# A change to a kernel

A Trainium2 kernel in raw Bass. Each change is traced through the code before it is run; then its result is given, and at the end why.

## The kernel

This version passes the check below.

~~~python
from contextlib import ExitStack
import concourse.bass as bass
from concourse import mybir
F32 = mybir.dt.float32
I32 = mybir.dt.int32
U32 = mybir.dt.uint32
ALU = mybir.AluOpType
ACT = mybir.ActivationFunctionType
P = 128
Q = 32
QUADS = P // Q
SLOTS = 32
GROUP = 4
BANKS = 2
PASSES = ((0, 16), (16, 28))
def chunks(g0, g1):
    return (g1 - g0) // QUADS
def pair_place(f, g):
    chunk0 = 0
    for g0, g1 in PASSES:
        if g < g1:
            return SLOTS * ((g - g0) // chunks(g0, g1)) + f, chunk0 + (g - g0) % chunks(g0, g1)
        chunk0 += chunks(g0, g1)
def dlrm_tower(nc, dense, ids, tables, w1_dense, w1_pairs, w2, vectors, out):
    B, D = dense.shape
    F = len(tables) + 1
    TILES = B // P
    N1, N2 = w1_dense.shape[2], w2.shape[2]
    C1, C2 = N1 // P, N2 // P
    FIRST, SECOND = PASSES
    CF, CS = chunks(*FIRST), chunks(*SECOND)
    WIDE = QUADS * (FIRST[1] - FIRST[0])
    GROUPS = [range(k, min(k + GROUP, F)) for k in range(0, F, GROUP)]
    NG = len(GROUPS)
    UNITS = 4
    UQ = Q // UNITS
    FIRST_GROUPS = FIRST[1] // GROUP
    LAST = TILES - 1
    assert C1 == 4 and C2 == 2 and D == P and NG == 7
    with ExitStack() as ctx:
        def sb(name, shape, dt=F32):
            return ctx.enter_context(nc.sbuf_tensor(name, shape, dt))
        def ps(name, shape):
            return ctx.enter_context(nc.psum_tensor(name, shape, F32))
        def sem(name):
            return ctx.enter_context(nc.semaphore(name))
        ids_sb = sb("ids_sb", [P, TILES, F - 1], I32)
        dense_sb = sb("dense_sb", [P, TILES, D])
        rows = sb("rows", [P, TILES, F - 1, D])
        cols = sb("cols", [P, TILES, P, SLOTS])
        pairs = sb("pairs", [P, TILES, CF + CS, P])
        identity = sb("identity", [P, P])
        w1d = sb("w1d", [P, 2, N1])
        w1ds = sb("w1ds", [P, N1])
        w1p = sb("w1p", [P, CF + CS, N1])
        w2s = sb("w2s", [P, C1, N2])
        vec = sb("vec", [P, C1 + C2 + C2])
        h1 = sb("h1", [P, C1, P])
        h2 = sb("h2", [P, C2, P])
        y = sb("y", [1, B])
        b1, b2, w3 = vec[:, 0:C1], vec[:, C1:C1 + C2], vec[:, C1 + C2:C1 + 2 * C2]
        y_tiles = y[:, :].rearrange("o (q k t) -> o t k q", k=QUADS, t=TILES)
        turned = ps("turned", [P, BANKS, GROUP, P])
        gram = ps("gram", [P, Q * WIDE])
        layer_ps = ps("layer_ps", [P, 2, 4 * P])
        h1_ps = [layer_ps[:, n // 2, n % 2 * P:(n % 2 + 1) * P] for n in range(C1)]
        h2_ps = [layer_ps[:, m, 2 * P:3 * P] for m in range(C2)]
        y_ps = layer_ps[0:1, 0, 3 * P:4 * P]
        ids_landed = sem("ids_landed")
        dense_landed = sem("dense_landed")
        gathered = [[sem(f"gathered{t}_{k}") for k in range(NG)] for t in range(TILES)]
        w1d_landed = sem("w1d_landed")
        w1p_landed = sem("w1p_landed")
        w2_landed = sem("w2_landed")
        vec_landed = sem("vec_landed")
        identity_zeroed = sem("identity_zeroed")
        identity_ready = sem("identity_ready")
        cols_zeroed = sem("cols_zeroed")
        w1d_summed = sem("w1d_summed")
        group_turned = [sem(f"group_turned{b}") for b in range(BANKS)]
        group_copied = [sem(f"group_copied{b}") for b in range(BANKS)]
        unit_done = sem("unit_done")
        unit_moved = [sem(f"unit_moved_{e}") for e in ("act", "dve")]
        first_done = sem("first_done")
        first_moved = [sem(f"first_moved_{e}") for e in ("act", "dve")]
        second_done = [sem(f"second_done_half{h}") for h in range(2)]
        second_moved = [sem(f"second_moved_{e}") for e in ("act", "dve")]
        h1_done = [sem(f"h1_done_{e}") for e in ("act", "dve")]
        h1_relued = [sem(f"h1_relued_{e}") for e in ("act", "dve")]
        h2_done = [sem(f"h2_done_{e}") for e in ("act", "dve")]
        h2_relued = [sem(f"h2_relued_{e}") for e in ("act", "dve")]
        y_done = sem("y_done")
        y_copied = sem("y_copied")
        y_stored = sem("y_stored")
        def bank(t, k):
            return (t * NG + k) % BANKS
        def uses(t, k, b):
            return (t * NG + k + BANKS - 1 - b) // BANKS
        block = ctx.enter_context(nc.Block())
        @block.sync
        def _(sp):
            sp.dma_start(ids_sb[:], ids.rearrange("(p t) f -> p t f", t=TILES)).then_inc(ids_landed, 16)
            sp.dma_start(dense_sb[:], dense.rearrange("(p t) d -> p t d", t=TILES)).then_inc(dense_landed, 16)
            sp.wait_ge(y_copied, TILES)
            sp.dma_start(out.rearrange("b o -> o b"), y[:]).then_inc(y_stored, 16)
            sp.wait_ge(y_stored, 16)
        @block.gpsimd
        def _(pool):
            pool.memset(identity[:], 0.0).then_inc(identity_zeroed, 1)
            pool.wait_ge(identity_zeroed, 1)
            pool.affine_select(out=identity[:], in_=identity[:], compare_op=ALU.not_equal, fill=1.0, base=0,
                               pattern=[[-1, P]], channel_multiplier=1).then_inc(identity_ready, 1)
            pool.wait_ge(ids_landed, 16)
            for t in range(TILES):
                for k in range(NG):
                    for f in GROUPS[k]:
                        if f > 0:
                            pool.indirect_dma_start(
                                rows[:, t, f - 1, :], None, tables[f - 1], bass.IndirectOffsetOnAxis(
                                    ap=ids_sb[:, t, f - 1:f].bitcast(U32), axis=0)
                            ).then_inc(gathered[t][k], 16)
        @block.tensor
        def _(pe):
            def transposes(t, k):
                b = bank(t, k)
                if t == 0 and k == 0:
                    pe.wait_ge(dense_landed, 16)
                pe.wait_ge(gathered[t][k], 16 * (len(GROUPS[k]) - (k == 0)))
                if uses(t, k, b) > 0:
                    pe.wait_ge(group_copied[b], uses(t, k, b))
                for n, f in enumerate(GROUPS[k]):
                    row = dense_sb[:, t, :] if f == 0 else rows[:, t, f - 1, :]
                    last = pe.transpose(turned[:, b, n, :], row, identity[:])
                last.then_inc(group_turned[b], 1)
            def wait_for_cols(t, groups):
                for b in range(BANKS):
                    pe.wait_ge(group_copied[b], uses(t, groups, b))
            def gram_of(t, q, slot, g0, g1):
                four = cols[:, t, QUADS * q:QUADS * (q + 1), :]
                return pe.matmul(gram[:, slot:slot + QUADS * (g1 - g0)], four.rearrange("d k f -> d (k f)"),
                                 four[:, :, g0:g1], start=True, stop=True)
            def gram_units(t, u0, u1):
                for u in range(u0, u1):
                    if UNITS * t + u >= 2:
                        for moved in unit_moved:
                            pe.wait_ge(moved, UNITS * t + u - 1)
                    for q in range(u * UQ, (u + 1) * UQ):
                        last = gram_of(t, q, q % (2 * UQ) * P, 0, SECOND[1])
                    last.then_inc(unit_done, 1)
            def gram_first(t):
                wait_for_cols(t, FIRST_GROUPS)
                for moved in unit_moved:
                    pe.wait_ge(moved, UNITS * t)
                for q in range(Q):
                    last = gram_of(t, q, q * WIDE, *FIRST)
                last.then_inc(first_done, 1)
            def gram_second(t):
                wait_for_cols(t, NG)
                for moved in first_moved:
                    pe.wait_ge(moved, 1)
                for half in range(2):
                    for q in range(half * Q // 2, (half + 1) * Q // 2):
                        last = gram_of(t, q, q * WIDE, SECOND[1] - FIRST[1], SECOND[1])
                    last.then_inc(second_done[half], 1)
            def layer1(n, weights, rhs, start=False, stop=False):
                return pe.matmul(h1_ps[n], weights[:, n * P:(n + 1) * P], rhs,
                                 start=start and n % 2 == 0, stop=stop, skip_group_check=True)
            def layer1_dense(t):
                pe.wait_ge(w1d_summed, 1)
                if t > 0:
                    pe.wait_ge(y_copied, t)
                for n in range(C1):
                    layer1(n, w1ds, cols[:, t, :, 0].rearrange("d (q k) -> d k q", k=QUADS), start=True)
            def layer1_pairs(t, c0, c1):
                pe.wait_ge(w1p_landed, 16)
                for c in range(c0, c1):
                    for n in range(C1):
                        last = layer1(n, w1p[:, c, :], pairs[:, t, c, :], stop=(c == CF + CS - 1))
                        if c == CF + CS - 1 and n % 2 == 1:
                            last.then_inc(h1_done[n // 2], 1)
            def layer2(t):
                pe.wait_ge(w2_landed, 16)
                for m in range(C2):
                    for n in range(C1):
                        if m == 0 and n % 2 == 0:
                            pe.wait_ge(h1_relued[n // 2], t + 1)
                        last = pe.matmul(h2_ps[m], w2s[:, n, m * P:(m + 1) * P], h1[:, n, :],
                                         start=(n == 0), stop=(n == C1 - 1))
                    last.then_inc(h2_done[m], 1)
            def layer3(t):
                pe.wait_ge(vec_landed, 16)
                for m in range(C2):
                    pe.wait_ge(h2_relued[m], t + 1)
                    last = pe.matmul(y_ps, w3[:, m:m + 1], h2[:, m, :], start=(m == 0), stop=(m == C2 - 1))
                last.then_inc(y_done, 1)
            pe.wait_ge(identity_ready, 1)
            for t in range(TILES):
                for k in range(NG):
                    s = t - 1
                    if s >= 0 and k == 0:
                        wait_for_cols(s, NG)
                        gram_units(s, 0, 2)
                    if s >= 0 and k == 1:
                        gram_units(s, 2, 4)
                        layer1_dense(s)
                    if s >= 0 and k == 2:
                        for moved in unit_moved:
                            pe.wait_ge(moved, UNITS * (s + 1))
                        layer1_pairs(s, 0, CF)
                    if s >= 0 and k == 3:
                        layer1_pairs(s, CF, CF + CS)
                    if s >= 0 and k == 4:
                        layer2(s)
                    if t == LAST and k == 4:
                        gram_first(t)
                    if s >= 0 and k == 5:
                        layer3(s)
                    transposes(t, k)
            gram_second(LAST)
            layer1_dense(LAST)
            layer1_pairs(LAST, 0, CF)
            for moved in second_moved:
                pe.wait_ge(moved, 1)
            layer1_pairs(LAST, CF, CF + CS)
            layer2(LAST)
            layer3(LAST)
        def copy_group(eng, copy, t, k):
            b = bank(t, k)
            eng.wait_ge(group_turned[b], uses(t, k, b) + 1)
            f0, n = GROUPS[k][0], len(GROUPS[k])
            copy(cols[:, t, :, f0:f0 + n].rearrange("d b f -> d f b"),
                 turned[:, b, 0:n, :]).then_inc(group_copied[b], 1)
        def move(copy, t, e, q0, q1, products, g0, g1, c0):
            n = chunks(g0, g1)
            for quad in (2 * e, 2 * e + 1):
                for j in range(QUADS):
                    last = copy(pairs[Q * j:Q * (j + 1), t, c0:c0 + n, Q * quad + q0:Q * quad + q1],
                                products[Q * quad:Q * (quad + 1), :, quad, n * j:n * (j + 1)]
                                .rearrange("f q c -> f c q"))
            return last
        def move_units(eng, copy, t, e, u0, u1):
            for u in range(u0, u1):
                eng.wait_ge(unit_done, UNITS * t + u + 1)
                unit = gram[:, u % 2 * UQ * P:(u % 2 + 1) * UQ * P].rearrange("f (q n) -> f q n", n=P)
                unit = unit[:, :, 0:QUADS * SECOND[1]].rearrange("f q (k g) -> f q k g", k=QUADS)
                q0, q1 = u * UQ, (u + 1) * UQ
                move(copy, t, e, q0, q1, unit[:, :, :, 0:FIRST[1]], *FIRST, 0)
                move(copy, t, e, q0, q1, unit[:, :, :, FIRST[1]:SECOND[1]], *SECOND, CF).then_inc(unit_moved[e], 1)
        def move_first(eng, copy, t, e):
            eng.wait_ge(first_done, 1)
            products = gram[:, :].rearrange("f (q k g) -> f q k g", k=QUADS, g=FIRST[1])
            move(copy, t, e, 0, Q, products, *FIRST, 0).then_inc(first_moved[e], 1)
        def move_second(eng, copy, t, e):
            products = gram[:, :].rearrange("f (q k g) -> f q k g", k=QUADS, g=FIRST[1])
            products = products[:, :, :, FIRST[1] - (SECOND[1] - SECOND[0]):]
            for half in range(2):
                eng.wait_ge(second_done[half], 1)
                q0, q1 = half * Q // 2, (half + 1) * Q // 2
                last = move(copy, t, e, q0, q1, products[:, q0:q1], *SECOND, CF)
            last.then_inc(second_moved[e], 1)
        @block.scalar
        def _(act):
            def relu_h1(t):
                act.wait_ge(h1_done[0], t + 1)
                for n in range(2):
                    last = act.activation(h1[:, n, :], h1_ps[n], ACT.Relu, bias=b1[:, n:n + 1])
                last.then_inc(h1_relued[0], 1)
            def relu_h2(t):
                act.wait_ge(h2_done[0], t + 1)
                act.activation(h2[:, 0, :], h2_ps[0], ACT.Relu, bias=b2[:, 0:1]).then_inc(h2_relued[0], 1)
            act.wait_ge(ids_landed, 16)
            act.dma_start(w1d[:], w1_dense).then_inc(w1d_landed, 16)
            act.dma_start(w1p[:], w1_pairs).then_inc(w1p_landed, 16)
            act.dma_start(vec[:], vectors).then_inc(vec_landed, 16)
            act.dma_start(w2s[:], w2).then_inc(w2_landed, 16)
            act.wait_ge(vec_landed, 16)
            act.wait_ge(cols_zeroed, 1)
            for t in range(TILES):
                for k in range(NG):
                    s = t - 1
                    if s >= 0 and k == 0:
                        move_units(act, act.copy, s, 0, 0, 2)
                    if s >= 0 and k == 1:
                        move_units(act, act.copy, s, 0, 2, 4)
                    if s >= 0 and k == 4:
                        relu_h1(s)
                        relu_h2(s)
                    if t == LAST and k == 4:
                        move_first(act, act.copy, t, 0)
                    if bank(t, k) == 0:
                        copy_group(act, act.copy, t, k)
            move_second(act, act.copy, LAST, 0)
            relu_h1(LAST)
            relu_h2(LAST)
        @block.vector
        def _(dve):
            def relu_h1(t):
                dve.wait_ge(h1_done[1], t + 1)
                for n in range(2, C1):
                    last = dve.tensor_scalar(h1[:, n, :], h1_ps[n], b1[:, n:n + 1], 0.0, ALU.add, ALU.max)
                last.then_inc(h1_relued[1], 1)
            def relu_h2(t):
                dve.wait_ge(h2_done[1], t + 1)
                dve.tensor_scalar(h2[:, 1, :], h2_ps[1], b2[:, 1:2], 0.0, ALU.add, ALU.max).then_inc(h2_relued[1], 1)
            def copy_y(t):
                dve.wait_ge(y_done, t + 1)
                dve.tensor_copy(y_tiles[:, t, :, :],
                                y_ps.rearrange("o (k q) -> o k q", k=QUADS)).then_inc(y_copied, 1)
            for t in range(LAST):
                dve.memset(cols[:, t, :, F:SLOTS], 0.0)
            dve.memset(cols[:, LAST, :, FIRST[1]:SLOTS], 0.0).then_inc(cols_zeroed, 1)
            dve.wait_ge(w1d_landed, 16)
            dve.tensor_tensor(w1ds[:], w1d[:, 0, :], w1d[:, 1, :], ALU.add).then_inc(w1d_summed, 1)
            dve.wait_ge(vec_landed, 16)
            dve.wait_ge(cols_zeroed, 1)
            for t in range(TILES):
                for k in range(NG):
                    s = t - 1
                    if s >= 0 and k == 0:
                        move_units(dve, dve.tensor_copy, s, 1, 0, 2)
                    if s >= 0 and k == 1:
                        move_units(dve, dve.tensor_copy, s, 1, 2, 4)
                    if s >= 0 and k == 4:
                        relu_h1(s)
                        relu_h2(s)
                    if t == LAST and k == 4:
                        move_first(dve, dve.tensor_copy, t, 1)
                    if s >= 0 and k == 5:
                        copy_y(s)
                    if bank(t, k) == 1:
                        copy_group(dve, dve.tensor_copy, t, k)
            move_second(dve, dve.tensor_copy, LAST, 1)
            relu_h1(LAST)
            relu_h2(LAST)
            copy_y(LAST)
def kernel(**inputs):
    import numpy as np
    import concourse.bacc as bacc
    from concourse.bass_utils import run_bass_kernel_spmd
    a = {k: np.ascontiguousarray(v) for k, v in inputs.items()}
    dense, ids = a["r_dense_features"], a["ids"]
    tables = [a[f"tbl_{n}"] for n in range(ids.shape[1])]
    w1, w2, w3 = a["W_top1"], a["W_top2"], a["W_top3"]
    D, F, N1 = dense.shape[1], len(tables) + 1, w1.shape[1]
    w1_dense = np.ascontiguousarray(np.stack([w1[:D], w1[-D:]], axis=1))
    w1_pairs = np.zeros((P, sum(chunks(*p) for p in PASSES), N1), w1.dtype)
    row = D
    for f in range(F):
        for g in range(f + 1, F):
            w1_pairs[pair_place(f, g)] = w1[row]
            row += 1
    arrays = {
        "dense": dense, "ids": ids,
        **{f"table{n}": t for n, t in enumerate(tables)},
        "w1_dense": w1_dense, "w1_pairs": w1_pairs,
        "w2": np.ascontiguousarray(w2.reshape(N1 // P, P, -1).transpose(1, 0, 2)),
        "vectors": np.concatenate([v.reshape(-1, P).T for v in (a["b_top1"], a["b_top2"], w3)], axis=1),
    }
    nc = bacc.Bacc("TRN2", target_bir_lowering=False, num_devices=1)
    ap = {k: nc.dram_tensor(k, v.shape, mybir.dt.from_np(v.dtype), kind="ExternalInput").ap()
          for k, v in arrays.items()}
    out = nc.dram_tensor("out", (dense.shape[0], 1), F32, kind="ExternalOutput").ap()
    dlrm_tower(nc, ap["dense"], ap["ids"], [ap[f"table{n}"] for n in range(len(tables))],
               ap["w1_dense"], ap["w1_pairs"], ap["w2"], ap["vectors"], out)
    arrays = {k: np.ascontiguousarray(v) for k, v in arrays.items()}
    return run_bass_kernel_spmd(nc, [arrays], core_ids=[0]).results[0]["out"]
~~~

## The check

Each version is built for the chip and then run in the instruction-level simulator with its race detector on. The run must end, and the outputs must be finite and agree with the reference within bounds. A version can fail by a data race, a semaphore race, a deadlock, NaN or inf, wrong values, a read of memory that it has not written, or a refusal by the build. The simulator fills memory that was never written with NaN and refuses most reads of bytes that still belong to an earlier tile.

## Change 1, to the kernel above

~~~diff
--- before.py
+++ after.py
@@ -2,6 +2,8 @@
 import concourse.bass as bass
 from concourse import mybir
 F32 = mybir.dt.float32
+BF16 = mybir.dt.bfloat16
+F16 = mybir.dt.float16
 I32 = mybir.dt.int32
 U32 = mybir.dt.uint32
 ALU = mybir.AluOpType
@@ -11,6 +13,8 @@
 QUADS = P // Q
 SLOTS = 32
 GROUP = 4
+RESIDENT = 4
+PARTS = 3
 BANKS = 2
 PASSES = ((0, 16), (16, 28))
 def chunks(g0, g1):
@@ -21,22 +25,25 @@
         if g < g1:
             return SLOTS * ((g - g0) // chunks(g0, g1)) + f, chunk0 + (g - g0) % chunks(g0, g1)
         chunk0 += chunks(g0, g1)
-def dlrm_tower(nc, dense, ids, tables, w1_dense, w1_pairs, w2, vectors, out):
+def dlrm_tower(nc, dense, ids, small, tables, w1_dense, w1_pairs, w2, vectors, out):
     B, D = dense.shape
-    F = len(tables) + 1
+    F = len(small) + 1 + len(tables)
     TILES = B // P
     N1, N2 = w1_dense.shape[2], w2.shape[2]
     C1, C2 = N1 // P, N2 // P
     FIRST, SECOND = PASSES
     CF, CS = chunks(*FIRST), chunks(*SECOND)
     WIDE = QUADS * (FIRST[1] - FIRST[0])
-    GROUPS = [range(k, min(k + GROUP, F)) for k in range(0, F, GROUP)]
+    GROUPS = [range(g, min(g + GROUP, F)) for g in range(RESIDENT, F, GROUP)]
     NG = len(GROUPS)
     UNITS = 4
     UQ = Q // UNITS
-    FIRST_GROUPS = FIRST[1] // GROUP
+    FIRST_GROUPS = -(-(FIRST[1] - RESIDENT) // GROUP)
     LAST = TILES - 1
-    assert C1 == 4 and C2 == 2 and D == P and NG == 7
+    V = small[0].shape[0]
+    VP = next(p for p in range(P, 0, -1) if V % p == 0)
+    VC = V // VP
+    assert C1 == 4 and C2 == 2 and D == P and NG >= 6 and TILES * P == 512 and V <= 2048
     with ExitStack() as ctx:
         def sb(name, shape, dt=F32):
             return ctx.enter_context(nc.sbuf_tensor(name, shape, dt))
@@ -46,10 +53,19 @@
             return ctx.enter_context(nc.semaphore(name))
         ids_sb = sb("ids_sb", [P, TILES, F - 1], I32)
         dense_sb = sb("dense_sb", [P, TILES, D])
-        rows = sb("rows", [P, TILES, F - 1, D])
+        rows = sb("rows", [P, TILES, len(tables), D])
         cols = sb("cols", [P, TILES, P, SLOTS])
-        pairs = sb("pairs", [P, TILES, CF + CS, P])
+        pairs = sb("pairs", [P, 2, CF + CS, P])
         identity = sb("identity", [P, P])
+        table = sb("table", [VP, RESIDENT, VC, D])
+        residue = sb("residue", [VP, VC, D])
+        parts = sb("parts", [VP, 2, PARTS, VC, D], BF16)
+        onehot = sb("onehot", [VP, 2, VC, TILES * P], BF16)
+        small_ids = sb("small_ids", [P, TILES, RESIDENT], F16)
+        all_ids = sb("all_ids", [VP, 2, TILES * P], F16)
+        identity16 = sb("identity16", [P, P], F16)
+        row_index = sb("row_index", [VP, VC], I32)
+        row_number = sb("row_number", [VP, VC])
         w1d = sb("w1d", [P, 2, N1])
         w1ds = sb("w1ds", [P, N1])
         w1p = sb("w1p", [P, CF + CS, N1])
@@ -63,11 +79,26 @@
         turned = ps("turned", [P, BANKS, GROUP, P])
         gram = ps("gram", [P, Q * WIDE])
         layer_ps = ps("layer_ps", [P, 2, 4 * P])
+        ids_ps = [gram[0:VP, j * TILES * P:(j + 1) * TILES * P] for j in range(2)]
+        found_ps = [gram[:, (2 + j) * TILES * P:(3 + j) * TILES * P] for j in range(2)]
         h1_ps = [layer_ps[:, n // 2, n % 2 * P:(n % 2 + 1) * P] for n in range(C1)]
         h2_ps = [layer_ps[:, m, 2 * P:3 * P] for m in range(C2)]
         y_ps = layer_ps[0:1, 0, 3 * P:4 * P]
         ids_landed = sem("ids_landed")
         dense_landed = sem("dense_landed")
+        table_landed = [sem(f"table_landed{j}") for j in range(RESIDENT)]
+        row_index_ready = sem("row_index_ready")
+        lookup_ready = sem("lookup_ready")
+        row_number_ready = sem("row_number_ready")
+        ids_spread = sem("ids_spread")
+        ids_copied = sem("ids_copied")
+        onehot_ready = sem("onehot_ready")
+        high_ready = sem("high_ready")
+        residue_ready = sem("residue_ready")
+        middle_ready = sem("middle_ready")
+        low_ready = sem("low_ready")
+        found = sem("found")
+        found_copied = sem("found_copied")
         gathered = [[sem(f"gathered{t}_{k}") for k in range(NG)] for t in range(TILES)]
         w1d_landed = sem("w1d_landed")
         w1p_landed = sem("w1p_landed")
@@ -101,6 +132,12 @@
         def _(sp):
             sp.dma_start(ids_sb[:], ids.rearrange("(p t) f -> p t f", t=TILES)).then_inc(ids_landed, 16)
             sp.dma_start(dense_sb[:], dense.rearrange("(p t) d -> p t d", t=TILES)).then_inc(dense_landed, 16)
+            for j in range(RESIDENT):
+                sp.dma_start(table[:, j], small[j].rearrange("(p c) d -> p c d", c=VC)).then_inc(table_landed[j], 16)
+            sp.dma_start(w1d[:], w1_dense).then_inc(w1d_landed, 16)
+            sp.dma_start(vec[:], vectors).then_inc(vec_landed, 16)
+            sp.dma_start(w1p[:], w1_pairs).then_inc(w1p_landed, 16)
+            sp.dma_start(w2s[:], w2).then_inc(w2_landed, 16)
             sp.wait_ge(y_copied, TILES)
             sp.dma_start(out.rearrange("b o -> o b"), y[:]).then_inc(y_stored, 16)
             sp.wait_ge(y_stored, 16)
@@ -110,13 +147,15 @@
             pool.wait_ge(identity_zeroed, 1)
             pool.affine_select(out=identity[:], in_=identity[:], compare_op=ALU.not_equal, fill=1.0, base=0,
                                pattern=[[-1, P]], channel_multiplier=1).then_inc(identity_ready, 1)
+            pool.iota(row_index[:], pattern=[[1, VC]], base=0, channel_multiplier=VC).then_inc(row_index_ready, 1)
             pool.wait_ge(ids_landed, 16)
             for t in range(TILES):
                 for k in range(NG):
                     for f in GROUPS[k]:
-                        if f > 0:
+                        n = f - RESIDENT - 1
+                        if n >= 0:
                             pool.indirect_dma_start(
-                                rows[:, t, f - 1, :], None, tables[f - 1], bass.IndirectOffsetOnAxis(
+                                rows[:, t, n, :], None, tables[n], bass.IndirectOffsetOnAxis(
                                     ap=ids_sb[:, t, f - 1:f].bitcast(U32), axis=0)
                             ).then_inc(gathered[t][k], 16)
         @block.tensor
@@ -129,9 +168,29 @@
                 if uses(t, k, b) > 0:
                     pe.wait_ge(group_copied[b], uses(t, k, b))
                 for n, f in enumerate(GROUPS[k]):
-                    row = dense_sb[:, t, :] if f == 0 else rows[:, t, f - 1, :]
+                    row = dense_sb[:, t, :] if f == RESIDENT else rows[:, t, f - RESIDENT - 1, :]
                     last = pe.transpose(turned[:, b, n, :], row, identity[:])
                 last.then_inc(group_turned[b], 1)
+            def spread_ids(j):
+                if j == 0:
+                    pe.wait_ge(lookup_ready, 1)
+                if j >= 2:
+                    pe.wait_ge(ids_copied, j - 1)
+                for t in range(TILES):
+                    last = pe.matmul(ids_ps[j % 2][:, t * P:(t + 1) * P],
+                                     small_ids[:, t, j:j + 1].to_broadcast([P, VP]), identity16[:],
+                                     start=True, stop=True)
+                last.then_inc(ids_spread, 1)
+            def look_up(j):
+                pe.wait_ge(onehot_ready, j + 1)
+                if j >= 2:
+                    pe.wait_ge(found_copied, j - 1)
+                for part, ready in enumerate((high_ready, middle_ready, low_ready)):
+                    pe.wait_ge(ready, j + 1)
+                    for c in range(VC):
+                        last = pe.matmul(found_ps[j % 2], parts[:, j % 2, part, c, :], onehot[:, j % 2, c, :],
+                                         start=(part == 0 and c == 0), stop=(part == PARTS - 1 and c == VC - 1))
+                last.then_inc(found, 1)
             def wait_for_cols(t, groups):
                 for b in range(BANKS):
                     pe.wait_ge(group_copied[b], uses(t, groups, b))
@@ -170,12 +229,12 @@
                 if t > 0:
                     pe.wait_ge(y_copied, t)
                 for n in range(C1):
-                    layer1(n, w1ds, cols[:, t, :, 0].rearrange("d (q k) -> d k q", k=QUADS), start=True)
+                    layer1(n, w1ds, cols[:, t, :, RESIDENT].rearrange("d (q k) -> d k q", k=QUADS), start=True)
             def layer1_pairs(t, c0, c1):
                 pe.wait_ge(w1p_landed, 16)
                 for c in range(c0, c1):
                     for n in range(C1):
-                        last = layer1(n, w1p[:, c, :], pairs[:, t, c, :], stop=(c == CF + CS - 1))
+                        last = layer1(n, w1p[:, c, :], pairs[:, t % 2, c, :], stop=(c == CF + CS - 1))
                         if c == CF + CS - 1 and n % 2 == 1:
                             last.then_inc(h1_done[n // 2], 1)
             def layer2(t):
@@ -193,11 +252,19 @@
                     pe.wait_ge(h2_relued[m], t + 1)
                     last = pe.matmul(y_ps, w3[:, m:m + 1], h2[:, m, :], start=(m == 0), stop=(m == C2 - 1))
                 last.then_inc(y_done, 1)
+            spread_ids(0)
+            spread_ids(1)
+            pe.wait_ge(cols_zeroed, 1)
             pe.wait_ge(identity_ready, 1)
             for t in range(TILES):
                 for k in range(NG):
+                    if t == 0 and k < RESIDENT:
+                        look_up(k)
+                        if k + 2 < RESIDENT:
+                            spread_ids(k + 2)
                     s = t - 1
                     if s >= 0 and k == 0:
+                        pe.wait_ge(found_copied, RESIDENT)
                         wait_for_cols(s, NG)
                         gram_units(s, 0, 2)
                     if s >= 0 and k == 1:
@@ -234,7 +301,7 @@
             n = chunks(g0, g1)
             for quad in (2 * e, 2 * e + 1):
                 for j in range(QUADS):
-                    last = copy(pairs[Q * j:Q * (j + 1), t, c0:c0 + n, Q * quad + q0:Q * quad + q1],
+                    last = copy(pairs[Q * j:Q * (j + 1), t % 2, c0:c0 + n, Q * quad + q0:Q * quad + q1],
                                 products[Q * quad:Q * (quad + 1), :, quad, n * j:n * (j + 1)]
                                 .rearrange("f q c -> f c q"))
             return last
@@ -261,6 +328,7 @@
         @block.scalar
         def _(act):
             def relu_h1(t):
+                act.wait_ge(vec_landed, 16)
                 act.wait_ge(h1_done[0], t + 1)
                 for n in range(2):
                     last = act.activation(h1[:, n, :], h1_ps[n], ACT.Relu, bias=b1[:, n:n + 1])
@@ -268,15 +336,32 @@
             def relu_h2(t):
                 act.wait_ge(h2_done[0], t + 1)
                 act.activation(h2[:, 0, :], h2_ps[0], ACT.Relu, bias=b2[:, 0:1]).then_inc(h2_relued[0], 1)
-            act.wait_ge(ids_landed, 16)
-            act.dma_start(w1d[:], w1_dense).then_inc(w1d_landed, 16)
-            act.dma_start(w1p[:], w1_pairs).then_inc(w1p_landed, 16)
-            act.dma_start(vec[:], vectors).then_inc(vec_landed, 16)
-            act.dma_start(w2s[:], w2).then_inc(w2_landed, 16)
-            act.wait_ge(vec_landed, 16)
-            act.wait_ge(cols_zeroed, 1)
+            def copy_ids(j):
+                act.wait_ge(ids_spread, j + 1)
+                if j >= 2:
+                    act.wait_ge(onehot_ready, j - 1)
+                act.copy(all_ids[:, j % 2, :], ids_ps[j % 2]).then_inc(ids_copied, 1)
+            def split_table(j):
+                act.wait_ge(table_landed[j], 16)
+                if j >= 2:
+                    act.wait_ge(found, j - 1)
+                act.copy(parts[:, j % 2, 0], table[:, j]).then_inc(high_ready, 1)
+                act.wait_ge(residue_ready, j + 1)
+                act.copy(parts[:, j % 2, 1], residue[:]).then_inc(middle_ready, 1)
+            def copy_found(j):
+                act.wait_ge(found, j + 1)
+                act.copy(cols[:, :, :, j].rearrange("d t b -> d (t b)"), found_ps[j % 2]).then_inc(found_copied, 1)
+            copy_ids(0)
+            split_table(0)
+            copy_ids(1)
             for t in range(TILES):
                 for k in range(NG):
+                    if t == 0 and k < RESIDENT:
+                        if k + 1 < RESIDENT:
+                            split_table(k + 1)
+                        if k + 2 < RESIDENT:
+                            copy_ids(k + 2)
+                        copy_found(k)
                     s = t - 1
                     if s >= 0 and k == 0:
                         move_units(act, act.copy, s, 0, 0, 2)
@@ -295,6 +380,7 @@
         @block.vector
         def _(dve):
             def relu_h1(t):
+                dve.wait_ge(vec_landed, 16)
                 dve.wait_ge(h1_done[1], t + 1)
                 for n in range(2, C1):
                     last = dve.tensor_scalar(h1[:, n, :], h1_ps[n], b1[:, n:n + 1], 0.0, ALU.add, ALU.max)
@@ -306,15 +392,40 @@
                 dve.wait_ge(y_done, t + 1)
                 dve.tensor_copy(y_tiles[:, t, :, :],
                                 y_ps.rearrange("o (k q) -> o k q", k=QUADS)).then_inc(y_copied, 1)
+            def one_hot(j):
+                dve.wait_ge(ids_copied, j + 1)
+                if j >= 2:
+                    dve.wait_ge(found, j - 1)
+                for c in range(VC):
+                    last = dve.tensor_scalar(onehot[:, j % 2, c, :], all_ids[:, j % 2, :], row_number[:, c:c + 1],
+                                             None, ALU.is_equal)
+                last.then_inc(onehot_ready, 1)
+            def split_table(j):
+                dve.wait_ge(high_ready, j + 1)
+                dve.tensor_tensor(residue[:], table[:, j], parts[:, j % 2, 0], ALU.subtract).then_inc(residue_ready, 1)
+                dve.wait_ge(middle_ready, j + 1)
+                dve.tensor_tensor(parts[:, j % 2, 2], residue[:], parts[:, j % 2, 1],
+                                  ALU.subtract).then_inc(low_ready, 1)
+            dve.wait_ge(identity_ready, 1)
+            dve.tensor_copy(identity16[:], identity[:])
+            dve.wait_ge(ids_landed, 16)
+            dve.tensor_copy(small_ids[:], ids_sb[:, :, 0:RESIDENT]).then_inc(lookup_ready, 1)
+            dve.wait_ge(row_index_ready, 1)
+            dve.tensor_copy(row_number[:], row_index[:]).then_inc(row_number_ready, 1)
+            dve.wait_ge(row_number_ready, 1)
+            one_hot(0)
+            split_table(0)
             for t in range(LAST):
                 dve.memset(cols[:, t, :, F:SLOTS], 0.0)
-            dve.memset(cols[:, LAST, :, FIRST[1]:SLOTS], 0.0).then_inc(cols_zeroed, 1)
-            dve.wait_ge(w1d_landed, 16)
-            dve.tensor_tensor(w1ds[:], w1d[:, 0, :], w1d[:, 1, :], ALU.add).then_inc(w1d_summed, 1)
-            dve.wait_ge(vec_landed, 16)
-            dve.wait_ge(cols_zeroed, 1)
+            dve.memset(cols[:, LAST, :, RESIDENT + FIRST_GROUPS * GROUP:SLOTS], 0.0).then_inc(cols_zeroed, 1)
             for t in range(TILES):
                 for k in range(NG):
+                    if t == 0 and k + 1 < RESIDENT:
+                        one_hot(k + 1)
+                        split_table(k + 1)
+                    if t == 0 and k == RESIDENT:
+                        dve.wait_ge(w1d_landed, 16)
+                        dve.tensor_tensor(w1ds[:], w1d[:, 0, :], w1d[:, 1, :], ALU.add).then_inc(w1d_summed, 1)
                     s = t - 1
                     if s >= 0 and k == 0:
                         move_units(dve, dve.tensor_copy, s, 1, 0, 2)
@@ -342,16 +453,21 @@
     tables = [a[f"tbl_{n}"] for n in range(ids.shape[1])]
     w1, w2, w3 = a["W_top1"], a["W_top2"], a["W_top3"]
     D, F, N1 = dense.shape[1], len(tables) + 1, w1.shape[1]
+    small_rows = min(len(t) for t in tables)
+    small = [n for n, t in enumerate(tables) if len(t) == small_rows][:RESIDENT]
+    order = small + [n for n in range(len(tables)) if n not in small]
+    slot = {n: s + (s >= len(small)) for s, n in enumerate(order)}
+    slot_of = [len(small)] + [slot[n] for n in range(len(tables))]
     w1_dense = np.ascontiguousarray(np.stack([w1[:D], w1[-D:]], axis=1))
     w1_pairs = np.zeros((P, sum(chunks(*p) for p in PASSES), N1), w1.dtype)
     row = D
     for f in range(F):
         for g in range(f + 1, F):
-            w1_pairs[pair_place(f, g)] = w1[row]
+            w1_pairs[pair_place(*sorted((slot_of[f], slot_of[g])))] = w1[row]
             row += 1
     arrays = {
-        "dense": dense, "ids": ids,
-        **{f"table{n}": t for n, t in enumerate(tables)},
+        "dense": dense, "ids": ids[:, order],
+        **{f"table{s}": tables[n] for s, n in enumerate(order)},
         "w1_dense": w1_dense, "w1_pairs": w1_pairs,
         "w2": np.ascontiguousarray(w2.reshape(N1 // P, P, -1).transpose(1, 0, 2)),
         "vectors": np.concatenate([v.reshape(-1, P).T for v in (a["b_top1"], a["b_top2"], w3)], axis=1),
@@ -360,7 +476,8 @@
     ap = {k: nc.dram_tensor(k, v.shape, mybir.dt.from_np(v.dtype), kind="ExternalInput").ap()
           for k, v in arrays.items()}
     out = nc.dram_tensor("out", (dense.shape[0], 1), F32, kind="ExternalOutput").ap()
-    dlrm_tower(nc, ap["dense"], ap["ids"], [ap[f"table{n}"] for n in range(len(tables))],
+    dlrm_tower(nc, ap["dense"], ap["ids"], [ap[f"table{s}"] for s in range(len(small))],
+               [ap[f"table{s}"] for s in range(len(small), len(order))],
                ap["w1_dense"], ap["w1_pairs"], ap["w2"], ap["vectors"], out)
     arrays = {k: np.ascontiguousarray(v) for k, v in arrays.items()}
     return run_bass_kernel_spmd(nc, [arrays], core_ids=[0]).results[0]["out"]
~~~

### Trace

1. Hunks in order.
- New constants BF16, F16, RESIDENT=4, PARTS=3.
- New argument `small`; F counts small tables, dense and gathered tables.
- GROUPS starts at slot 4; FIRST_GROUPS = 3; V, VP, VC; the assert gives TILES=4, V<=2048, NG>=6.
- `rows` shrinks, `pairs` gets two slots; new SBUF tensors `table`, `residue`, `parts`, `onehot`, `small_ids`, `all_ids`, `identity16`, `row_index`, `row_number`.
- `ids_ps` and `found_ps` alias `gram`; new semaphores.
- SP issues the table and weight DMAs.
- Pool: `iota`, new gather indices.
- PE: `spread_ids`, `look_up`, dense at slot 4, `pairs[t % 2]`, waits on `cols_zeroed` and `found_copied`.
- `move` writes `pairs[t % 2]`.
- ACT: `copy_ids`, `split_table`, `copy_found`; its DMAs and its waits on `ids_landed`, `cols_zeroed` go; `vec_landed` moves into `relu_h1`.
- DVE: `one_hot`, `split_table`, casts, new memset range, `w1ds` sum moved, its wait on `cols_zeroed` removed.
- Host: feature slots reordered.

2. Sizes. The old NG==7 gives F in 25..28, and NG>=6 holds with 21..24 grouped features, so NG=6, which still covers k=5 for `layer3`. With NG even, bank(t,k)=k%2 and uses(t,k,b)=(6t+k+1-b)//2, the count of earlier groups on bank b. For t=1,k=0,b=0 this is 3 (k=0,2,4), as required. `wait_for_cols(t,3)` covers slots 4..15, giving 0..15 with the resident slots. V is not printed.

3. SBUF space per partition, for F=27: ids 416, dense 2048, rows 4·22·512=45056, cols 65536, pairs 7168, identity 512, w1d 4096, w1ds 2048, w1p 14336, w2s 4096, h1 2048, h2 1024, y 2048, all_ids 2048, small items under 500: about 153 KB. Each unit of VC adds table 2048, residue 512, parts 1536, onehot 2048, about 6.1 KB. For V=1000 (VP=125, VC=8) that is about 202,200 bytes against roughly 212,992 usable. V=2000 would give VC=16 and overflow. The input shapes are left out, so the total cannot be closed. The old kernel held `rows` at 53 KB and `pairs` at 14 KB, and both shrink.

4. PSUM aliasing. `gram` has 32·64=2048 columns, four banks: `ids_ps[0]`, `ids_ps[1]`, `found_ps[0]`, `found_ps[1]` each fill one. `spread_ids(2)` rewrites bank 0 after `ids_copied >= 1`; `spread_ids(3)` after `>= 2`. `look_up(2)` waits `found_copied >= 1`. The four `start=True` matmuls into one bank accumulate nothing, and the Trainium skill, PSUM, says such a flag clears bits, not data. Is the first gram write safe? It follows `pe.wait_ge(found_copied, RESIDENT)`; ACT's `copy_ids(3)` is covered too, since `look_up(3)` waited `onehot_ready >= 4`, which waited `ids_copied >= 4`. All four banks are free by then.

5. Progress. PE: spread0, spread1, wait `cols_zeroed`. DVE raises it after `one_hot(0)` and `split_table(0)`, which need `ids_copied 1`, `high_ready 1`, `middle_ready 1`. ACT does `copy_ids(0)`, then `split_table(0)`, needing `table_landed[0]` and `residue_ready 1`. Met.
- k=0: ACT `split_table(1)` pairs with DVE `split_table(1)`, after `one_hot(1)` (needs `copy_ids(1)`, done). `copy_ids(2)` needs spread2, issued after `look_up(0)`. Then `copy_found(0)`, `copy_group(0,0)`.
- k=1: ACT `split_table(2)` needs found 1 and `residue_ready 3`; DVE `one_hot(2)` needs `ids_copied 3` and found 1, both met. `look_up(1)` is ready, spread3 follows, `copy_ids(3)` needs `onehot_ready 2`.
- k=2: `look_up(2)` needs counts of 3, met at k=1. ACT `split_table(3)` needs DVE past `copy_group(0,1)`, which needs transposes(0,1), issued before `look_up(2)`.
- k=3: `look_up(3)` needs counts of 4. No cycle appears.

6. `residue` has one buffer. DVE writes it for j+1 after its own `parts[..., 2]` op for j read it. ACT's read for j is covered by `dve.wait_ge(middle_ready, j + 1)` earlier on DVE. Is the DVE read for j ordered before the DVE write for j+1? `low_ready` is waited on only by PE. For j+1>=2, `one_hot` waits `found >= j`, which covers `low_ready j`, that is split j-1, not split j. So this write-after-read rests on DVE's queue alone, with VC `one_hot` ops in between. The Trainium skill, VectorE, warns about same-engine read-after-write; the PSUM page calls the VectorE queue strict FIFO. Here the read is in the earlier instruction and the write in a later one, several instructions on. How the detector treats that is not printed, so this stays a possible fault.

7. Same-engine reads after writes. The low op reads `residue` after `middle_ready`, which ACT raises after waiting `residue_ready`, raised on completion of the write. `row_number` has its own wait. `identity16` and the earlier `one_hot` ops are signalled by a later op on the same FIFO queue (`lookup_ready`, `onehot_ready`). ACT reads `table` after `table_landed[j]`; DVE reaches it through `high_ready`.

8. Double buffers. `parts[j%2]` and `onehot[j%2]` for j>=2 wait `found >= j-1`; DVE's low write comes after its `one_hot` wait. `all_ids` waits `onehot_ready >= j-1`. `pairs[s%2]` for tile s is written after `unit_done`, raised by gram matmuls issued after `layer1_pairs(s-2)`; matmuls complete in program order. `move_first(3)` writes slot 1, last read by tile 1, before `first_done`. Tile 2's slot 0 is untouched.

9. Removed `cols_zeroed` waits. The LAST memset covers slots 16..31, of which 16..26 (for F=27) are later overwritten by `copy_group(3,3..5)`. PE waits `cols_zeroed` before any transpose, and each copy waits `group_turned`, so both ACT and DVE copies follow the memset's completion. In `gram_first(3)` the stationary operand reads all 32 slots while slots 16..19 may be copied: transposes(3,3) precede it at k=3. The old code placed `gram_first` at k=4 before transposes(3,4), with groups 0..3 covering slots 0..15. Now group 3 covers slots 16..19, and `transposes(3,3)` is issued before `gram_first`. `wait_for_cols(3,3)` waits uses(3,3,0)=(21+1)//2=11 and uses(3,3,1)=21//2=10. Bank 1 holds groups k=1,3,5: nine from tiles 0..2, then (3,1) is the tenth and (3,3) the eleventh. So the copy of (3,3) is not awaited.

10. Following that. DVE at t=3,k=3 runs `copy_group(3,3)`, writing `cols[:, 3, :, 16:20]` after `group_turned[1] >= 11`. PE at k=4 runs `layer2(2)`, then `gram_first(3)`, whose `four.rearrange("d k f -> d (k f)")` reads slots 16..19. Does `layer2(2)` order them? It waits `h1_relued[1] >= 3`, raised by DVE's `relu_h1(2)` at k=4, which DVE issues after `copy_group(3,3)`. On the FIFO queue that later increment stands behind the copy, so the suspicion of step 9 closes through this wait. Groups (3,4) and (3,5) are turned after `gram_first` and copied after it. Products of rows 16..19 with columns below 16 meet zero weights and are finite.

11. Values. Ids below 2048 are exact in F16; `row_index` = p·VC+c matches the table's `(p c)` layout. High, middle and low bf16 parts sum to near fp32. `found_ps` columns t·128+p match `cols` `(t b)`. `ids_sb` column f-1 and `tables[f-5]` agree with `order`, and `slot_of` puts dense at 4. The `gathered` count for k=0 is 3·16. `relu_h2` and `layer3` follow `vec_landed` waits.

12. Weighing. No certain fault appears. The possible ones are the `residue` reuse in step 6, the broadcast stationary operand and SBUF space, both resting on unseen lines. The riskiest access is `gram_first(3)` reading slots 16..19, closed by `pe.wait_ge(h1_relued[n // 2], t + 1)` in `layer2`. The forecast is a pass.

Verdict before the run: it passes the check (chance of passing: 62 in 100).

### Result

The version failed with a data race.

~~~text
RaceCondition: Single-core race (core 0)
WRITE(residue) without proper synchronization with prior op READ(residue) which is DVE instruction #13, but this WRITE is only synchronized with DVE instructions through #12.
Prior Instruction I-1364 : DVE TensorTensor wait:S[middle_ready]>=1 out=[dt.bfloat16@parts_set+2048:[[6144, 125], [1, 1024]]] in=[dt.float32@residue_set:[[1024, 125], [1, 1024]], dt.bfloat16@parts_set+1024:[[6144, 125], [1, 1024]]] op=AluOpType.subtract  update:S[low_ready]++1
Current Instruction I-1379 : DVE TensorTensor wait:S[high_ready]>=2 out=[dt.float32@residue_set:[[1024, 125], [1, 1024]]] in=[dt.float32@table_set+1024:[[4096, 125], [1, 1024]], dt.bfloat16@parts_set+3072:[[6144, 125], [1, 1024]]] op=AluOpType.subtract  update:S[residue_ready]++1
~~~

## Trying a fix

Step 6 already found this fault: I-1364, DVE #13, reads `residue` for table 0, and I-1379 overwrites it for table 1. `middle_ready` at 1 covers DVE only through #12. Waiting for `low_ready` to reach j supplies the missing completion without a second buffer.

~~~diff
--- before.py
+++ after.py
@@ -402,4 +402,6 @@
                 last.then_inc(onehot_ready, 1)
             def split_table(j):
+                if j > 0:
+                    dve.wait_ge(low_ready, j)
                 dve.wait_ge(high_ready, j + 1)
                 dve.tensor_tensor(residue[:], table[:, j], parts[:, j % 2, 0], ALU.subtract).then_inc(residue_ready, 1)
~~~

Each rewrite of `residue` now follows completion of the preceding low subtraction. Its `low_ready` increment is already queued on DVE before the wait, so no cycle is added, and no space is used. The buffers under `found`, `onehot_ready` and `ids_copied` have cross-engine waits. Remaining risks are a hidden race around `gram_first`, or wrong handling of the broadcast operand. The build and space total evidently got through, so a pass is likely. Chance of passing: 86 in 100.

The patched version passed the check.

The run confirms that waiting for `low_ready` before each `residue` rewrite satisfies the detector, at the build's sizes; it was not run on a chip. The patch cures the fault: each rewrite now has a completion edge from the preceding read, also for j = 2 and 3, which the message does not name. It gives up only DVE's freedom to issue the rewrite before that completion. A second `residue` slot was another place to mend: the `found` wait in `one_hot` already covers its reuse.

## Why change 1 failed

The deciding rule shows in the message: a VectorE write over bytes that an earlier VectorE instruction reads needs an explicit drain, or a semaphore chain from the completion of that read or of a later compute instruction on that engine, and queue order does not count. These lines are new, and in the first kernel DVE rewrites no buffer that it has read.

Chip harm is unsettled. The Trainium skill, VectorE, measures a same-engine read-after-write hazard, removed by one intervening op. This one is a write after a read, and before the rewrite that the message names four memsets and eight `one_hot` ops intervene.

The trace in hindsight. Step 6 found the exact pair: "this write-after-read rests on DVE's queue alone". It then left it as "a possible fault", and step 12 said "No certain fault appears". The printed code hinted at the detector's rule, though for a read and a write after a write: it guards DVE against itself with `dve.wait_ge(row_number_ready, 1)` and, in the old kernel, `dve.wait_ge(cols_zeroed, 1)`.

Step 6's chain for j+1>=2 is true, and it covers one split too few. For j+1=1 `one_hot` has no `found` wait at all.

Step 12 named the wrong riskiest access. The `gram_first` read of slots 16..19, the broadcast operand and the SBUF total all stand unchanged in the patched version, which passed. The message's shapes confirm VP=125, VC=8.

To carry over. When a raw Bass change lets an engine rewrite a buffer that the same engine has read, check that the rewrite waits, directly or through a chain, on an increment by the last compute instruction that read it or by a later compute instruction on that engine, or that an explicit drain of that engine stands between. The race detector did not accept VectorE queue order for this write-after-read.
